# A change to a kernel

A Trainium2 kernel in raw Bass. Each change is traced through the code before it is run; then its result is given, and at the end why.

## The kernel

This version passes the check below. Parts that the changes do not touch are left out, as marked.

~~~python
from contextlib import ExitStack
import concourse.bass as bass
from concourse import mybir
ALU = mybir.AluOpType
ACT = mybir.ActivationFunctionType
F32 = mybir.dt.float32
F32R = mybir.dt.float32r
U32 = mybir.dt.uint32
AX_X = mybir.AxisListType.X
EPS = 1e-5
def build(nc, x, conv_w, class_emb, q_g, q_b, wq, kv_g, kv_b, wkv, proj_w, proj_b, gq_g, gq_b, gwq,
          gkv_g, gkv_b, gwkv, gproj_w, gproj_b, mod_w, mod_b, aWq, abq, aWk, abk, aWv, abv, rel,
          W1, b1, W2, b2, Wg, bg, out):
    B, CIN, IMG, _ = x.shape
    C = conv_w.shape[0]
    PS = conv_w.shape[2]
    P = 128
    KC = C // P
    GRID = IMG // PS
    CS = 3
    NW = (GRID // CS) ** 2
    NP = CS * CS
# ... lines 23 to 25 left out
    T = NW + 1
    H16 = rel.shape[0]
    DK = C // H16
    E, _, HID = W1.shape
    J = HID // P
# ... lines 31 to 33 left out
    K = CL * PS
# ... lines 35 to 48 left out
    BANKS = -(-T // 2)
    with ExitStack() as ctx:
        def sb(name, shape, dt=F32):
            return ctx.enter_context(nc.sbuf_tensor(name, shape, dt))
        def sem(name):
            return ctx.enter_context(nc.semaphore(name))
        psum = ctx.enter_context(nc.psum_tensor("psum", [P, 8, 512], F32))
        PATCH_BANK = (0, 1, 2)
        CONV_BANK = (3, 4)
        TURN_BANK = 5
        RESULT_BANK = (6, 7)
        XT_BANK = (4, 5, 6)
        HIDDEN_BANK = (0, 2)
        EXPERT_BANK = 4
        GATE_BANK = 7
        ident = sb("ident", [P, P])
        minus_half = sb("minus_half", [P, 16])
# ... lines 66 to 72 stand in the diff
        b1_cols = cols[:, 0:E * J].rearrange("p (e j) -> p e j", e=E)
        kvg_cols = cols[:, E * J:E * J + KC]
        kvb_cols = cols[:, E * J + KC:E * J + 2 * KC]
        row = {name: sb("row_" + name, [P, width]) for name, width in (
            ("q_g", C), ("q_b", C), ("proj_b", C), ("gkv_g", C), ("gkv_b", C), ("gproj_b", C), ("mod_b", C),
            ("class", C), ("qkv_b", 3 * C), ("bg", E))}
# ... lines 79 to 98 left out
        def sbt(name, shape, dt=F32):
            return tokenizer_memory.enter_context(nc.sbuf_tensor(name, shape, dt))
# ... lines 101 to 134 left out
        def sbs(name, shape, dt=F32):
            return start_memory.enter_context(nc.sbuf_tensor(name, shape, dt))
# ... lines 137 to 140 left out
        row["gq_g"] = sbs("row_gq_g", [P, C])
        row["gq_b"] = sbs("row_gq_b", [P, C])
# ... lines 143 to 148 left out
        w1_raw = sb("w1_raw", [P, KC, HID])
        w2_raw = sb("w2_raw", [P, J, C])
# ... lines 151 to 160 left out
        xt_f = sb("xt_f", [P, KC, TOK])
        xt_hi = sb("xt_hi", [P, KC, TOK], F32R)
        xt_lo = sb("xt_lo", [P, KC, TOK], F32R)
        g8 = sb("g8", [P, 6, T, E])
# ... lines 165 to 171 stand in the diff
        h_lo = sb("h_lo", [P, 2, TOK], F32R)
        fin = sb("fin", [P, T, C])
        first_loaded = sem("first_loaded")
        early_loaded = sem("early_loaded")
        wkv_loaded = sem("wkv_loaded")
        late_loaded = sem("late_loaded")
        lines_loaded = [sem(f"lines_loaded_{r}") for r in range(CS)]
        w1_loaded = sem("w1_loaded")
        w2_loaded = sem("w2_loaded")
        stored = sem("stored")
        ident_made = sem("ident_made")
        consts_made = sem("consts_made")
# ... lines 184 to 213 left out
        shifted = sem("shifted")
        exp_done = sem("exp_done")
# ... lines 216 to 230 left out
        xt_turned = sem("xt_turned")
        xt_split = sem("xt_split")
        gate_scored = sem("gate_scored")
# ... lines 234 to 239 stand in the diff
        w_lo_done = sem("w_lo_done")
        hidden_done = sem("hidden_done")
        relu_done = sem("relu_done")
        h_hi_done = sem("h_hi_done")
        h_split = sem("h_split")
        hidden_used = sem("hidden_used")
        acc_ready = sem("acc_ready")
# ... lines 247 to 256 left out
        def extras(s):
            found = [(kind, w) for w in range(NW) for kind, at in
                     (("query", QUERY), ("proj", PROJ), ("mod", MOD), ("gkv", GKV), ("qkv", QKV))
                     if s == NP * w + at]
# ... lines 261 to 280 left out
        def copied(kind, w, part=0):
            return result_order.index((kind, w, part)) + 1
        def slot_of(t):
            w, n = divmod(t, NP)
            return n // CS, ((w % 2) * CS + n % CS) * PS
        VAR_ORDER = [found for s in range(STEPS) for found in
                     [("class", 0)] * (s == CLASSQ - 1)
# ... lines 288 to 294 stand in the diff
        def pair_products(eng, w, own, a, b):
            if own:
                return eng.tensor_tensor(prod[:, 0:w + 1, :], akv[:, T - 1 - w:T, 0:C],
                                         aq[:, w, :].unsqueeze(1).broadcast_to([P, w + 1, C]), ALU.mult)
            return eng.tensor_tensor(prod[:, w + 1 + a:w + 1 + b, :], aq[:, a:b, :],
                                     akv[:, T - 1 - w, 0:C].unsqueeze(1).broadcast_to([P, b - a, C]), ALU.mult)
        def weigh_tokens(eng, i):
            return eng.tensor_tensor(att_prod[:, i].rearrange("p j (h d) -> p j h d", h=H16),
                                     akv[:, :, C:2 * C].rearrange("p j (h d) -> p j h d", h=H16),
                                     att_s[:, 1, i].rearrange("p h j -> p j h").unsqueeze(3).broadcast_to(
                                         [P, T, H16, DK]), ALU.mult)
        block = ctx.enter_context(nc.Block())
        @block.sync
        def _(sp):
            rows_of = x.rearrange("b c (r k) x -> r b c (k x)", k=PS)
            def load_lines(hy, r):
                sp.dma_start(lines[:, r].rearrange("p (c k) x -> p c (k x)", c=CIN),
                             rows_of[hy * CS + r]).then_inc(lines_loaded[r], 16)
            def load(dst, src, which):
                sp.dma_start(dst, src).then_inc(which, 16)
            load(conv_raw[:], conv_w.rearrange("(h o) c y x -> o h (c y x)", o=P), first_loaded)
            load(rows_in[0:E * J], b1.rearrange("e (j p) -> (e j) p", p=P), early_loaded)
            load(rows_in[E * J:E * J + KC], kv_g.rearrange("(k p) -> k p", p=P), early_loaded)
            load(rows_in[E * J + KC:E * J + 2 * KC], kv_b.rearrange("(k p) -> k p", p=P), early_loaded)
            load_lines(0, 0)
            load(wkv_raw[:], wkv.rearrange("(k p) n -> p k n", p=P), wkv_loaded)
            load_lines(0, 1)
            load_lines(0, 2)
            for name, src in (("class", class_emb), ("gq_g", gq_g), ("gq_b", gq_b), ("q_g", q_g), ("q_b", q_b),
                              ("proj_b", proj_b), ("gkv_g", gkv_g), ("gkv_b", gkv_b), ("gproj_b", gproj_b),
                              ("mod_b", mod_b), ("bg", bg)):
                load(row[name][:], src.partition_broadcast(P), late_loaded)
            for dst, src in ((gwq_sb[:], gwq), (wq_sb[:], wq), (proj_sb[:], proj_w), (gwkv_sb[:], gwkv),
                             (mod_sb[:], mod_w), (gproj_sb[:], gproj_w), (qkv_w[:, :, 0:C], aWq),
                             (qkv_w[:, :, C:2 * C], aWk), (qkv_w[:, :, 2 * C:3 * C], aWv), (wg_sb[:], Wg)):
                load(dst, src.rearrange("(k p) n -> p k n", p=P), late_loaded)
# ... lines 331 to 352 stand in the diff
            sp.wait_ge(stored, 16 * T)
        def piece(j):
            if j < J // 2:
                k, h = divmod(j, J // 2 // KC)
                wide = HID * KC // (J // 2)
                cut = slice(h * wide, (h + 1) * wide)
                return w1_raw[:, k, cut], lambda u: w1_hi[u][:, k, cut], lambda u: w1_lo[u][:, k, cut]
            a = (j - J // 2) * 2
            return w2_raw[:, a:a + 2, :], lambda u: w2_hi[u][:, a:a + 2, :], lambda u: w2_lo[u][:, a:a + 2, :]
        @block.scalar
        def _(act):
            act.wait_ge(cols_turned, 1)
            nc.scalar.activation(cols[:], psum[:, RESULT_BANK[0], 0:E * J + 2 * KC], ACT.Copy).then_inc(cols_copied, 1)
            act.wait_ge(conv_mean_made, 1)
            for k in range(NK):
                nc.scalar.activation(conv_hi[0:K, k, 0:C], psum[0:K, k, 0:C], ACT.Identity,
                                     bias=conv_mean[0:K, 1, k:k + 1]).then_inc(conv_hi_done, 1)
            def patch_highs(t):
                if t >= 2:
                    act.wait_ge(conv_done, t - 1)
                for g, (a, b) in enumerate(GROUPS):
                    act.wait_ge(patch_turned, 2 * t + g + 1)
                    nc.scalar.activation(patch_hi[0:K, t % 2, a:b, :],
                                         psum[0:K, PATCH_BANK[(2 * t + g) % 3], 0:(b - a) * P],
                                         ACT.Copy).then_inc(patch_hi_done, 1)
            def copy_centred(t):
                act.wait_ge(conv_done, t + 1)
                if t >= CEN_RING:
                    act.wait_ge(turned, turn_order.index(("kv", t - CEN_RING)) + 1)
                    act.wait_ge(sumsq_done, t - CEN_RING + 1)
                    act.wait_ge(red_summed, t - CEN_RING + 1)
                nc.scalar.activation(cen[:, t % CEN_RING, :], psum[:, CONV_BANK[t % 2], 0:CW], ACT.Copy).then_inc(cen_copied, 1)
            def copy_turned(item):
# ... lines 386 to 391 left out
                nc.scalar.activation(dst, psum[:, TURN_BANK, 0:C], ACT.Copy).then_inc(turn_copied, 1)
# ... lines 393 to 417 left out
            for s in range(STEPS):
                if s < NT:
                    patch_highs(s)
                if s == 0:
                    act.wait_ge(kv_bias_made, 1)
                    nc.scalar.activation(kv_bias[:], psum[:, RESULT_BANK[1], :], ACT.Copy).then_inc(kv_bias_copied, 1)
# ... lines 424 to 435 left out
                for w in range(NW):
                    if s == NP * w + SCORE + 2:
                        act.wait_ge(shifted, w + 1)
                        nc.scalar.activation(score[:, 2], score[:, 1], ACT.Exp).then_inc(exp_done, 1)
                if SPLIT0 <= s < SPLIT0 + J:
                    j = s - SPLIT0
                    act.wait_ge(w1_loaded if j < J // 2 else w2_loaded, 16)
                    raw, hi, _ = piece(j)
                    nc.scalar.activation(hi(0), raw, ACT.Copy).then_inc(w_hi_done, 1)
                if s == GATT:
                    act.wait_ge(shifted, NW + 1)
                    nc.scalar.activation(gscore[:, 2], gscore[:, 1], ACT.Exp).then_inc(exp_done, 1)
            act.wait_ge(shifted, NW + 2)
            nc.scalar.activation(att_s[:, 2], att_s[:, 1], ACT.Exp).then_inc(exp_done, 1)
            for n, i in enumerate(XT_ORDER):
                act.wait_ge(xt_turned, n + 1)
                src = psum[:, XT_BANK[n % 3], 0:C].rearrange("p (k t) -> p k t", k=KC)
                nc.scalar.activation(xt_hi[:, :, i * P:(i + 1) * P], src, ACT.Copy)
# ... lines 454 to 486 stand in the diff
            pe.wait_ge(first_loaded, 16)
            for k in range(NK):
                for h in range(KC):
                    last = nc.tensor.transpose(psum[0:K, k, h * P:(h + 1) * P],
                                               conv_raw[:, h, START[k] * PS:START[k] * PS + K], ident[:])
            last.then_inc(conv_w_turned, 1)
            pe.wait_ge(early_loaded, 16 * 3)
            n = E * J + 2 * KC
            nc.tensor.transpose(psum[:, RESULT_BANK[0], 0:n], rows_in[:], ident[0:n, 0:n]).then_inc(cols_turned, 1)
            def kv_bias_product():
                pe.wait_ge(kvb_widened, 1)
                pe.wait_ge(wkv_loaded, 16)
                for k in range(KC):
                    last = nc.tensor.matmul(psum[:, RESULT_BANK[1], :], kvb_wide[:, k, :], wkv_raw[:, k, :],
                                            start=(k == 0), stop=(k == KC - 1))
                last.then_inc(kv_bias_made, 1)
            def turn_patches(t):
                pe.wait_ge(patches_gathered, t + 1)
                for g, (a, b) in enumerate(GROUPS):
# ... lines 506 to 510 left out
                    for k in range(a, b):
                        last = nc.tensor.transpose(psum[0:K, bank, (k - a) * P:(k - a + 1) * P],
                                                   patches[:, t % 3, START[k] * PS:START[k] * PS + K], ident[:])
                    last.then_inc(patch_turned, 1)
            def convolve(t):
# ... lines 516 to 525 left out
                for m, (p, w) in enumerate(passes):
                    last = nc.tensor.matmul(dst, p, w, start=(m == 0), stop=(m == len(passes) - 1))
                last.then_inc(conv_done, 1)
            def turn(item):
# ... lines 530 to 559 left out
                for k in range(KC):
                    last = nc.tensor.transpose(psum[:, TURN_BANK, k * P:(k + 1) * P],
                                               src[:, k * P:(k + 1) * P], ident[:])
                last.then_inc(turned, 1)
            def project(kind, w, part):
# ... lines 565 to 591 left out
                for m, (p, m_w) in enumerate(passes):
                    last = nc.tensor.matmul(psum[:, bank, 0:width], p, m_w, start=(m == 0),
                                            stop=(m == len(passes) - 1))
                last.then_inc(projected, 1)
            for s in range(STEPS):
# ... lines 597 to 600 left out
                if s == CLASSQ:
                    pe.wait_ge(late_loaded, 16 * LATE)
# ... lines 603 to 614 left out
            for n, i in enumerate(PE_SUMS):
                if i in POOL_QUERIES:
                    pe.wait_ge(pool_valued, POOL_QUERIES.index(i) + 1)
                else:
                    pe.wait_ge(dve_valued, DVE_QUERIES.index(i) + 1)
                pe.wait_ge(token_done, T)
                nc.tensor.matmul(psum[:, n, 0:C], ident[:], hs[:, i, :], start=True, stop=False)
                for j in range(T):
                    last = nc.tensor.matmul(psum[:, n, 0:C], ident[:], att_prod[:, i, j, :], start=False,
                                            stop=(j == T - 1))
                last.then_inc(values_summed, 1)
            for n, i in enumerate(XT_ORDER):
# ... lines 627 to 630 left out
                for k in range(KC):
                    last = nc.tensor.transpose(psum[:, XT_BANK[n % 3], k * P:(k + 1) * P],
                                               h1[:, i, k * P:(k + 1) * P], ident[:])
                last.then_inc(xt_turned, 1)
            pe.wait_ge(xt_copied, T)
            for i in range(T):
                for k in range(KC):
                    last = nc.tensor.matmul(psum[:, GATE_BANK, i * E:(i + 1) * E],
                                            xt_f[:, k, i * P:(i + 1) * P], wg_sb[:, k, :],
# ... lines 640 to 648 stand in the diff
                          ((w1_hi[u][:, k, cut], xt_hi[:, k, :]), (w1_hi[u][:, k, cut], xt_lo[:, k, :]),
                           (w1_lo[u][:, k, cut], xt_hi[:, k, :]))]
                for m, (w, xt) in enumerate(passes):
                    for a in range(2):
# ... lines 653 to 665 stand in the diff
                              (h_lo[:, j % 2, cut], w2_hi[u][:, j, :]))
                    for m, (h, w) in enumerate(passes):
# ... lines 668 to 715 stand in the diff
            def link(ins):
                chain[0] += 1
                ins.then_inc(pool_chain, 1)
                pool.wait_ge(pool_chain, chain[0])
            link(nc.gpsimd.memset(ident[:], 0.0))
# ... lines 721 to 726 stand in the diff
            def power(dst, src, done):
                nc.gpsimd.tensor_tensor(dst, src, minus_half[:, 0:src.shape[1]], ALU.pow).then_inc(done, 1)
            def sum_reduced(t):
# ... lines 730 to 737 left out
            def gather_patches(t):
# ... lines 739 to 744 left out
                nc.gpsimd.tensor_scalar(patches[:, t % 3, :].rearrange("p (l x) -> p l x", x=PS),
                                        lines[:, r, :, col:col + PS], 1.0, 0.0, ALU.mult, ALU.add
# ... lines 747 to 749 left out
            for k in range(KC):
                last = nc.gpsimd.tensor_copy(kvb_wide[:, k, :], kvb_cols[:, k:k + 1].broadcast_to([P, P]))
            last.then_inc(kvb_widened, 1)
            for s in range(STEPS):
# ... lines 754 to 757 left out
                for w in range(NW):
                    at = s - NP * w
                    if at == RED:
                        pool.wait_ge(var_done, VAR_ORDER.index(("red", w)) + 1)
# ... lines 762 to 766 left out
                        if w == 0:
                            pool.wait_ge(late_loaded, 16 * LATE)
# ... lines 769 to 787 left out
                    if at == LOCAL:
                        pool.wait_ge(var_done, VAR_ORDER.index(("local", w)) + 1)
# ... lines 790 to 798 left out
                if s == CLASSQ - 1:
                    pool.wait_ge(var_done, VAR_ORDER.index(("class", 0)) + 1)
                    power(rs[:, NW:T], ve[:, NW:T], rstd_done)
                if SPLIT0 <= s < SPLIT0 + J:
                    j = s - SPLIT0
                    raw, hi, lo = piece(j)
                    pool.wait_ge(w_hi_done, j + 1)
                    nc.gpsimd.tensor_tensor(lo(0), raw, hi(0).bitcast(F32), ALU.subtract).then_inc(w_lo_done, 1)
            pool.wait_ge(probs_done, NW + 2)
            for i in POOL_QUERIES:
                weigh_tokens(nc.gpsimd, i).then_inc(pool_valued, 1)
            pool.wait_ge(var_done, VAR_ORDER.index("attention") + 1)
            power(rs[:, 1:T], ve[:, 1:T], rstd_done)
# ... lines 812 to 817 stand in the diff
            pool.wait_ge(var_done, VAR_ORDER.index("output") + 1)
            power(rs[:], ve[:], rstd_done)
        @block.vector
        def _(dve):
            chain = [0]
            def link(ins):
                chain[0] += 1
                return ins.then_inc(dve_chain, 1)
            def settle():
                dve.wait_ge(dve_chain, chain[0])
            V = nc.vector
            dve.wait_ge(conv_w_turned, 1)
            link(V.tensor_reduce(conv_mean[0:K, 0, :], psum[0:K, 0:NK, 0:C], AX_X, ALU.add))
            settle()
            V.tensor_scalar(conv_mean[0:K, 1, :], conv_mean[0:K, 0, :], -1.0 / C, None, ALU.mult
                            ).then_inc(conv_mean_made, 1)
            link(V.tensor_scalar(conv_mean[0:K, 0, :], conv_mean[0:K, 0, :], 1.0 / C, None, ALU.mult))
            dve.wait_ge(conv_mean_made, 1)
            settle()
            mean_twice = conv_mean[0:K, 0, :].unsqueeze(2).broadcast_to([K, NK, 2])
            link(V.tensor_copy(conv_hi[0:K, :, C:CW], mean_twice))
            settle()
            link(V.tensor_tensor(conv_lo[0:K, :, C:CW], mean_twice, conv_hi[0:K, :, C:CW].bitcast(F32), ALU.subtract))
            for k in range(NK):
                dve.wait_ge(conv_hi_done, k + 1)
                V.scalar_tensor_tensor(out=conv_lo[0:K, k, 0:C], in0=psum[0:K, k, 0:C],
                                       scalar=conv_mean[0:K, 1, k:k + 1], in1=conv_hi[0:K, k, 0:C].bitcast(F32),
                                       op0=ALU.add, op1=ALU.subtract).then_inc(conv_w_centred, 1)
# ... lines 846 to 849 left out
            def split_wkv():
# ... lines 851 to 855 left out
                for k in range(KC):
                    last = V.scalar_tensor_tensor(out=wkv_lo[:, k, :], in0=wkv_raw[:, k, :], scalar=kvg_cols[:, k:k + 1],
                                                  in1=wkv_hi[:, k, :].bitcast(F32), op0=ALU.mult, op1=ALU.subtract)
                last.then_inc(wkv_split, 1)
            def patch_lows(t):
                for g, (a, b) in enumerate(GROUPS):
                    dve.wait_ge(patch_hi_done, 2 * t + g + 1)
                    V.tensor_tensor(patch_lo[0:K, t % 2, a:b, :],
                                    psum[0:K, PATCH_BANK[(2 * t + g) % 3], 0:(b - a) * P].rearrange(
                                        "p (k t) -> p k t", t=P),
                                    patch_hi[0:K, t % 2, a:b, :].bitcast(F32), ALU.subtract).then_inc(patch_lo_done, 1)
            def turn_low(t):
                dve.wait_ge(turn_copied, turn_order.index(("kv", t)) + 1)
                V.tensor_tensor(turn_lo[:, t % 2, :], psum[:, TURN_BANK, 0:C], turn_hi[:, t % 2, :].bitcast(F32),
                                ALU.subtract).then_inc(turn_lo_done, 1)
# ... lines 871 to 890 left out
            def reduced_query(w):
                dve.wait_ge(rstd_done, VAR_ORDER.index(("red", w)) + 1)
# ... lines 893 to 896 left out
                V.tensor_tensor(redln[:], work[:], row["q_b"][:], ALU.add).then_inc(redln_done, 1)
# ... lines 898 to 908 left out
            def softmax_shift(w):
# ... lines 910 to 917 left out
                V.tensor_tensor(score[:, 1], score[:, 0], stat8[:, 0, :].unsqueeze(1).broadcast_to([P, NP, H8]),
                                ALU.subtract).then_inc(shifted, 1)
            def softmax_weights(w):
                dve.wait_ge(exp_done, w + 1)
# ... lines 922 to 928 left out
                V.tensor_tensor(probe[:, 1], probe[:, 0], rstd[:, w, 0:NP].unsqueeze(2).broadcast_to([P, NP, H8]),
                                ALU.mult).then_inc(probs_done, 1)
# ... lines 931 to 935 left out
            def sum_values(w, part):
                cut = slice(part * C // 2, (part + 1) * C // 2)
# ... lines 938 to 948 left out
            def score_pairs(w):
                dve.wait_ge(qkv_done, w + 1)
                first = max(0, w - POOL_PAIRS)
# ... lines 952 to 964 left out
            for s in range(STEPS):
# ... lines 966 to 973 left out
                if s == CLASSQ - 1:
                    dve.wait_ge(late_loaded, 16 * LATE)
                    layer_norm_stats(row["class"][:], NW)
                if s == CLASSQ:
                    dve.wait_ge(rstd_done, VAR_ORDER.index(("class", 0)) + 1)
                    layer_norm(class_ln[:], row["class"][:], NW, row["gq_g"][:], row["gq_b"][:], class_ln_done)
                for w in range(NW):
                    at = s - NP * w
                    if at == RED:
# ... lines 983 to 988 left out
                        V.tensor_scalar(var_eps[:, w, NP:NP + 1], sumsq[:, w, NP:NP + 1], 1.0 / (C * NP * NP), EPS,
                                        ALU.mult, ALU.add).then_inc(var_done, 1)
# ... lines 991 to 1020 left out
                    if at == LOCAL + 1:
                        dve.wait_ge(rstd_done, VAR_ORDER.index(("local", w)) + 1)
                        layer_norm(kvln[:], local[:, w % 2, :], w, row["gkv_g"][:], row["gkv_b"][:], kvln_done)
                    if at == TOKEN:
                        dve.wait_ge(result_copied, copied("mod", w))
                        V.tensor_tensor(hs[:, w, :], res[:, 1, :], row["mod_b"][:], ALU.add).then_inc(token_done, 1)
# ... lines 1027 to 1034 left out
                if s == GATT:
# ... lines 1036 to 1038 left out
                    V.tensor_tensor(gscore[:, 1], gscore[:, 0], gstat[:, 0, :].unsqueeze(1).broadcast_to([P, NW, H8]),
                                    ALU.subtract).then_inc(shifted, 1)
                    dve.wait_ge(exp_done, NW + 1)
# ... lines 1042 to 1045 left out
                    V.tensor_tensor(gprob[:], gscore[:, 2], gstat[:, 2, :].unsqueeze(1).broadcast_to([P, NW, H8]),
                                    ALU.mult).then_inc(probs_done, 1)
# ... lines 1048 to 1053 left out
                if s == CLASSO + 2:
# ... lines 1055 to 1057 left out
                    V.tensor_tensor(hs[:, NW, :], work[:], row["class"][:], ALU.add).then_inc(token_done, 1)
# ... lines 1059 to 1072 left out
            V.tensor_tensor(att_s[:, 1], att_s[:, 0], att_m[:, 0].unsqueeze(3).broadcast_to(over_keys),
                            ALU.subtract).then_inc(shifted, 1)
            dve.wait_ge(exp_done, NW + 2)
# ... lines 1076 to 1079 left out
            V.tensor_tensor(att_s[:, 1], att_s[:, 2], att_m[:, 2].unsqueeze(3).broadcast_to(over_keys),
                            ALU.mult).then_inc(probs_done, 1)
# ... lines 1082 to 1084 left out
            for n, i in enumerate(DVE_SUMS):
                dve.wait_ge(dve_valued, DVE_QUERIES.index(i) + 1)
# ... lines 1087 to 1093 left out
            def stats(i):
                if i in PE_SUMS:
                    dve.wait_ge(values_summed, PE_SUMS.index(i) + 1)
# ... lines 1097 to 1106 left out
            dve.wait_ge(rstd_done, VAR_ORDER.index("attention") + 1)
            for n, i in enumerate(XT_ORDER):
                if i == 0:
                    dve.wait_ge(rstd_done, VAR_ORDER.index("attention_last") + 1)
                V.tensor_scalar(h1[:, i, :], attended(i), mv[:, i, 0:1], rs[:, i:i + 1], ALU.subtract, ALU.mult
                                ).then_inc(h1_done, 1)
            for n, i in enumerate(XT_ORDER):
                dve.wait_ge(xt_copied, n + 1)
                V.tensor_tensor(xt_lo[:, :, i * P:(i + 1) * P],
                                psum[:, XT_BANK[n % 3], 0:C].rearrange("p (k t) -> p k t", k=KC),
                                xt_hi[:, :, i * P:(i + 1) * P].bitcast(F32), ALU.subtract).then_inc(xt_split, 1)
            def normalise(src, dst, which, done):
# ... lines 1119 to 1122 left out
                    link(V.bn_aggr(mv[:, i, :], bn[:, i, :]))
                settle()
                V.tensor_scalar(ve[:], mv[:, :, 1], EPS, None, ALU.add).then_inc(var_done, 1)
                dve.wait_ge(rstd_done, VAR_ORDER.index(which) + 1)
# ... lines 1127 to 1186 stand in the diff
                                                  scalar=gates[:, i, bass.ds(e, 1)], in1=acc[:, i, :],
                                                  op0=ALU.mult, op1=ALU.add)
# ... lines 1189 to 1226 stand in the diff
    "L0_tok_la_ln_kv_g", "L0_tok_la_ln_kv_b", "L0_tok_la_wkv", "L0_tok_la_proj_w", "L0_tok_la_proj_b",
    "L0_tok_ga_ln_q_g", "L0_tok_ga_ln_q_b", "L0_tok_ga_wq", "L0_tok_ga_ln_kv_g", "L0_tok_ga_ln_kv_b",
    "L0_tok_ga_wkv", "L0_tok_ga_proj_w", "L0_tok_ga_proj_b", "L0_tok_mod_w", "L0_tok_mod_b",
    "L0_attn_Wq", "L0_attn_bq", "L0_attn_Wk", "L0_attn_bk", "L0_attn_Wv", "L0_attn_bv", "L0_attn_rel_emb",
# ... lines 1231 to 1249 left out
~~~

## The check

Each version is built for the chip and then run in the instruction-level simulator with its race detector on. The run must end, and the outputs must be finite and agree with the reference within bounds. A version can fail by a data race, a semaphore race, a deadlock, NaN or inf, wrong values, a read of memory that it has not written, or a refusal by the build. The simulator fills memory that was never written with NaN and refuses most reads of bytes that still belong to an earlier tile.

## Change 1, to the kernel above

~~~diff
--- before.py
+++ after.py
@@ -66,7 +66,7 @@
         iota8i = sb("iota8i", [P, E], mybir.dt.int32)
         iota8 = sb("iota8", [P, E])
         wg_sb = sb("wg_sb", [P, KC, E])
-        b2_sb = sb("b2_sb", [E, C])
+        ones = sb("ones", [P, 1])
         qkv_w = sb("qkv_w", [P, KC, 3 * C])
         rows_in = sb("rows_in", [E * J + 2 * KC, P])
         cols = sb("cols", [P, E * J + 2 * KC])
@@ -165,7 +165,11 @@
         gt = sb("gt", [P, 10, T])
         top_at = sb("top_at", [P, T, E], U32)
         gates = sb("gates", [P, T, E])
-        gates_t = sb("gates_t", [E, T, P])
+        gates_t = sb("gates_t", [T * E, P])
+        b2_wide = sb("b2_wide", [T * E, T, C])
+        gate_sums = sb("gate_sums", [P, E])
+        order = sb("order", [1, 4, E])
+        table = sb("table", [1, E], mybir.dt.int32)
         acc = sb("acc", [P, T, C])
         h_f = sb("h_f", [P, 2, TOK])
         h_hi = sb("h_hi", [P, 2, TOK], F32R)
@@ -234,6 +238,10 @@
         gates_done = sem("gates_done")
         gates_turned = sem("gates_turned")
         gates_t_copied = sem("gates_t_copied")
+        gates_summed = sem("gates_summed")
+        table_made = sem("table_made")
+        b2_cleared = sem("b2_cleared")
+        b2_loaded = sem("b2_loaded")
         gate_bias_done = sem("gate_bias_done")
         gate_bias_used = sem("gate_bias_used")
         w_hi_done = sem("w_hi_done")
@@ -288,7 +296,10 @@
                      + [("red", w) for w in range(NW) if s == NP * w + RED]
                      + [("local", w) for w in range(NW) if s == NP * w + LOCAL]]
         VAR_ORDER += ["attention", "attention_last", "output"]
-        LATE = 26
+        FIRST = (E - 2, E - 1)
+        OTHERS = E - 2
+        COUNT = OTHERS
+        LATE = 25
         POOL_PAIRS = 3
         def pairs_step(w):
             return NP * w + QKVB + 1 if w < NW else CLASSO + 5
@@ -331,22 +342,29 @@
             for n, src in enumerate((abq, abk, abv)):
                 load(row["qkv_b"][:, n * C:(n + 1) * C], src.partition_broadcast(P), late_loaded)
             load(rel_rows[:], rel[:, 0:2 * T - 1].partition_broadcast(P), late_loaded)
-            load(b2_sb[:], b2, late_loaded)
             for r in range(CS):
                 sp.wait_ge(patches_gathered, NP + CS * r + CS)
                 load_lines(1, r)
             sp.wait_ge(patches_gathered, NT)
-            sp.dma_start(w1_raw[:], W1[0].rearrange("(k p) h -> p k h", p=P)).then_inc(w1_loaded, 16)
-            sp.dma_start(w2_raw[:], W2[0].rearrange("(j p) c -> p j c", p=P)).then_inc(w2_loaded, 16)
+            sp.dma_start(w1_raw[:], W1[FIRST[0]].rearrange("(k p) h -> p k h", p=P)).then_inc(w1_loaded, 16)
+            sp.dma_start(w2_raw[:], W2[FIRST[0]].rearrange("(j p) c -> p j c", p=P)).then_inc(w2_loaded, 16)
             w1_rows = W1.rearrange("e (k p) h -> e p k h", p=P)
             w2_rows = W2.rearrange("e (j p) c -> e p j c", p=P)
-            with sp.Fori(1, E) as e:
-                sp.wait_ge(w_lo_done, J * e - J // 2)
+            def load_expert(k, e):
+                sp.wait_ge(w_lo_done, J * k - J // 2)
                 sp.dma_start(w1_raw[:], w1_rows[bass.ds(e, 1)].rearrange("e p k h -> (e p) k h")
                              ).then_inc(w1_loaded, 16)
-                sp.wait_ge(w_lo_done, J * e)
+                sp.wait_ge(w_lo_done, J * k)
                 sp.dma_start(w2_raw[:], w2_rows[bass.ds(e, 1)].rearrange("e p j c -> (e p) j c")
                              ).then_inc(w2_loaded, 16)
+            load_expert(1, FIRST[1])
+            sp.wait_ge(b2_cleared, 1)
+            for i in range(T):
+                sp.dma_start(b2_wide[i * E:(i + 1) * E, i, :], b2).then_inc(b2_loaded, 16)
+            sp.wait_ge(table_made, 1)
+            pairs = sp.value_load(table[0:1, COUNT:COUNT + 1], min_val=1, max_val=OTHERS // 2)
+            with sp.Fori(0, 2 * pairs) as i:
+                load_expert(i + 2, sp.value_load(table[0:1, bass.ds(i, 1)], min_val=0, max_val=OTHERS - 1))
             for i in range(T):
                 sp.wait_ge(fin_done, i + 1)
                 sp.dma_start(out[:, i, :], fin[:, i, :]).then_inc(stored, 16)
@@ -454,33 +472,41 @@
                 nc.scalar.activation(xt_f[:, :, i * P:(i + 1) * P], src, ACT.Copy).then_inc(xt_copied, 1)
             act.wait_ge(shifted, NW + 3)
             nc.scalar.activation(g8[:, 2], g8[:, 1], ACT.Exp).then_inc(exp_done, 1)
-            act.wait_ge(shifted, NW + 4)
-            nc.scalar.activation(gt[:, 6], gt[:, 5], ACT.Exp).then_inc(exp_done, 1)
-            def relu(e, j):
-                act.wait_ge(hidden_done, J * e + j + 1)
+            def relu(k, e, j):
+                act.wait_ge(hidden_done, J * k + j + 1)
                 if j >= 2:
-                    act.wait_ge(h_split, J * e + j - 1)
+                    act.wait_ge(h_split, J * k + j - 1)
                 b = HIDDEN_BANK[j % 2]
                 nc.scalar.activation(h_f[:, j % 2, :].rearrange("p (a t) -> p a t", a=2),
                                      psum[:, b:b + 2, 0:HALF], ACT.Relu,
                                      bias=b1_cols[:, bass.ds(e, 1), j]).then_inc(relu_done, 1)
-            def split_high(e, u, j):
+            def split_high(k, u, j):
                 raw, hi, _ = piece(j)
                 if j == 0:
-                    act.wait_ge(w1_loaded, 16 * e + 16)
+                    act.wait_ge(w1_loaded, 16 * k + 16)
                 if j == J // 2:
-                    act.wait_ge(w2_loaded, 16 * e + 16)
+                    act.wait_ge(w2_loaded, 16 * k + 16)
                 nc.scalar.activation(hi(u), raw, ACT.Copy).then_inc(w_hi_done, 1)
-            def expert(e, u, more):
+            def pair_exp():
+                act.wait_ge(shifted, NW + 4)
+                nc.scalar.activation(gt[:, 6], gt[:, 5], ACT.Exp).then_inc(exp_done, 1)
+            def expert(k, e, u, more=True, beside=lambda j: None):
                 for j in range(J):
-                    relu(e, j)
+                    beside(j)
+                    relu(k, e, j)
                     if more:
-                        split_high(e + 1, 1 - u, j)
-            with act.Fori(0, E // 2 - 1) as i:
-                expert(2 * i, 0, True)
-                expert(2 * i + 1, 1, True)
-            expert(E - 2, 0, True)
-            expert(E - 1, 1, False)
+                        split_high(k + 1, 1 - u, j)
+            def expert_at(i):
+                return act.value_load(table[0:1, bass.ds(i, 1)], min_val=0, max_val=OTHERS - 1)
+            expert(0, FIRST[0], 0, beside=lambda j: pair_exp() if j == 3 else None)
+            expert(1, FIRST[1], 1)
+            act.wait_ge(table_made, 1)
+            pairs = act.value_load(table[0:1, COUNT:COUNT + 1], min_val=1, max_val=OTHERS // 2)
+            with act.Fori(0, pairs - 1) as i:
+                expert(2 * i + 2, expert_at(2 * i), 0)
+                expert(2 * i + 3, expert_at(2 * i + 1), 1)
+            expert(2 * pairs, expert_at(2 * pairs - 2), 0)
+            expert(2 * pairs + 1, expert_at(2 * pairs - 1), 1, more=False)
         @block.tensor
         def _(pe):
             pe.wait_ge(ident_made, 1)
@@ -640,9 +666,9 @@
                                             start=(k == 0), stop=(k == KC - 1))
             last.then_inc(gate_scored, 1)
             pe.wait_ge(xt_split, T)
-            def hidden(e, u, j):
+            def hidden(n_slot, u, j):
                 if j >= 2:
-                    pe.wait_ge(relu_done, J * e + j - 1)
+                    pe.wait_ge(relu_done, J * n_slot + j - 1)
                 b = HIDDEN_BANK[j % 2]
                 cut = slice(j * P, (j + 1) * P)
                 passes = [(w, xt) for k in range(KC) for w, xt in
@@ -653,13 +679,13 @@
                         last = nc.tensor.matmul(psum[:, b + a, 0:HALF], w, xt[:, a * HALF:(a + 1) * HALF],
                                                 start=(m == 0), stop=(m == len(passes) - 1))
                 last.then_inc(hidden_done, 1)
-            def outer(e, u, j):
-                pe.wait_ge(h_split, J * e + j + 1)
+            def outer(n_slot, u, j):
+                pe.wait_ge(h_split, J * n_slot + j + 1)
                 if j == 0:
-                    pe.wait_ge(w_lo_done, J * e + J)
+                    pe.wait_ge(w_lo_done, J * n_slot + J)
                 for i in range(T):
                     if j == 0 and i % 2 == 0:
-                        pe.wait_ge(acc_ready, BANKS * e + i // 2 + 1)
+                        pe.wait_ge(acc_ready, BANKS * n_slot + i // 2 + 1)
                     dst = psum[:, EXPERT_BANK + i // 2, (i % 2) * C:(i % 2 + 1) * C]
                     cut = slice(i * P, (i + 1) * P)
                     passes = ((h_hi[:, j % 2, cut], w2_hi[u][:, j, :]), (h_hi[:, j % 2, cut], w2_lo[u][:, j, :]),
@@ -668,48 +694,49 @@
                         last = nc.tensor.matmul(dst, h, w, start=(j == 0 and m == 0 and i % 2 == 0),
                                                 stop=(j == J - 1 and m == 2), skip_group_check=True)
                 last.then_inc(hidden_used, 1)
-            def turn_gates(tiles):
-                for i in tiles:
-                    last = nc.tensor.transpose(psum[0:E, GATE_BANK, (i % 4) * P:(i % 4 + 1) * P], gates[:, i, :],
-                                               ident[:])
-                last.then_inc(gates_turned, 1)
             def second_bias(tiles):
-                for i in tiles:
-                    last = nc.tensor.matmul(psum[:, GATE_BANK, (i % 2) * C:(i % 2 + 1) * C], gates_t[:, i, :],
-                                            b2_sb[:], start=True, stop=True, skip_group_check=True)
-                last.then_inc(gate_bias_done, 1)
+                cut = slice(tiles[0], tiles[-1] + 1)
+                nc.tensor.matmul(psum[:, GATE_BANK, 0:len(tiles) * C], gates_t[:],
+                                 b2_wide[:, cut, :].rearrange("r t c -> r (t c)"),
+                                 start=True, stop=True).then_inc(gate_bias_done, 1)
             def beside(n):
-                if n == 1:
-                    pe.wait_ge(gates_done, 1)
-                    turn_gates(range(0, 4))
-                if n == 3:
+                if n == 5:
+                    pe.wait_ge(gates_done, 2)
+                    nc.tensor.matmul(psum[0:1, GATE_BANK, 0:E], ones[:], gate_sums[:], start=True, stop=True
+                                     ).then_inc(gates_summed, 1)
+                if n == 7:
+                    pe.wait_ge(table_made, 1)
+                    nc.tensor.transpose(psum[0:T * E, GATE_BANK, 0:P], gates.rearrange("p t e -> p (t e)"), ident[:]
+                                        ).then_inc(gates_turned, 1)
+                if n == J + 2:
+                    pe.wait_ge(b2_loaded, 16 * T)
                     pe.wait_ge(gates_t_copied, 1)
-                    turn_gates(range(4, T))
-                if n == 5:
-                    pe.wait_ge(gates_t_copied, 2)
                     second_bias(range(0, 2))
-                if n == 7:
+                if n == J + 4:
                     pe.wait_ge(gate_bias_used, 1)
                     second_bias(range(2, 4))
-                if n == J + 3:
+                if n == J + 6:
                     pe.wait_ge(gate_bias_used, 2)
                     second_bias(range(4, T))
-            def expert(e, u, more=True, beside=lambda j: None):
+            def expert(k, u, more=True, beside=lambda j: None):
                 for j in range(1, J):
-                    hidden(e, u, j)
-                    outer(e, u, j - 1)
+                    hidden(k, u, j)
+                    outer(k, u, j - 1)
                     beside(j)
                 if more:
-                    pe.wait_ge(w_lo_done, J * e + J + J // 2)
-                    hidden(e + 1, 1 - u, 0)
-                outer(e, u, J - 1)
+                    pe.wait_ge(w_lo_done, J * k + J + J // 2)
+                    hidden(k + 1, 1 - u, 0)
+                outer(k, u, J - 1)
             pe.wait_ge(w_lo_done, J // 2)
             hidden(0, 0, 0)
-            with pe.Fori(0, E // 2 - 1) as i:
-                expert(2 * i, 0)
-                expert(2 * i + 1, 1)
-            expert(E - 2, 0, beside=beside)
-            expert(E - 1, 1, more=False, beside=lambda j: beside(J + j))
+            expert(0, 0, beside=beside)
+            expert(1, 1, beside=lambda j: beside(J + j))
+            pairs = pe.value_load(table[0:1, COUNT:COUNT + 1], min_val=1, max_val=OTHERS // 2)
+            with pe.Fori(0, pairs - 1) as i:
+                expert(2 * i + 2, 0)
+                expert(2 * i + 3, 1)
+            expert(2 * pairs, 0)
+            expert(2 * pairs + 1, 1, more=False)
         @block.gpsimd
         def _(pool):
             chain = [0]
@@ -721,6 +748,7 @@
             nc.gpsimd.affine_select(out=ident[:], in_=ident[:], compare_op=ALU.not_equal, fill=1.0, base=0,
                                     pattern=[[-1, P]], channel_multiplier=1).then_inc(ident_made, 1)
             nc.gpsimd.memset(minus_half[:], -0.5)
+            nc.gpsimd.memset(ones[:], 1.0)
             nc.gpsimd.iota(iota8i[:], pattern=[[1, E]], base=0, channel_multiplier=0).then_inc(consts_made, 1)
             pool.wait_ge(consts_made, 1)
             nc.gpsimd.tensor_copy(iota8[:], iota8i[:]).then_inc(consts_made, 1)
@@ -812,6 +840,7 @@
             pool.wait_ge(var_done, VAR_ORDER.index("attention_last") + 1)
             power(rs[:, 0:1], ve[:, 0:1], rstd_done)
             pool.wait_ge(h1_done, T)
+            nc.gpsimd.memset(b2_wide[:], 0.0).then_inc(b2_cleared, 1)
             for b in range(BANKS):
                 cut = slice(2 * b, min(2 * b + 2, T))
                 nc.gpsimd.tensor_copy(acc[:, cut, :], h1[:, cut, :]).then_inc(acc_ready, 1)
@@ -1127,60 +1156,91 @@
                 for i in range(T):
                     V.tensor_scalar(dst[:, i, :], src[:, i, :], mv[:, i, 0:1], rs[:, i:i + 1], ALU.subtract, ALU.mult
                                     ).then_inc(done, 1)
-            dve.wait_ge(gate_scored, 1)
             per_token = [P, T, E]
-            link(V.tensor_tensor(g8[:, 0], psum[:, GATE_BANK, 0:T * E].rearrange("p (t e) -> p t e", e=E),
-                                 row["bg"][:].unsqueeze(1).broadcast_to(per_token), ALU.add))
-            settle()
-            link(V.tensor_reduce(gt[:, 0], g8[:, 0], AX_X, ALU.max))
-            settle()
-            V.tensor_tensor(g8[:, 1], g8[:, 0], gt[:, 0].unsqueeze(2).broadcast_to(per_token), ALU.subtract
-                            ).then_inc(shifted, 1)
-            dve.wait_ge(exp_done, NW + 3)
-            link(V.tensor_reduce(gt[:, 1], g8[:, 2], AX_X, ALU.add))
-            settle()
-            link(V.reciprocal(gt[:, 2], gt[:, 1]))
-            settle()
-            link(V.tensor_tensor(g8[:, 3], g8[:, 2], gt[:, 2].unsqueeze(2).broadcast_to(per_token), ALU.mult))
-            settle()
-            for i in range(T):
-                link(V.max(g8[:, 4, i], g8[:, 3, i]))
-            settle()
-            for i in range(T):
-                link(V.max_index(top_at[:, i], g8[:, 4, i], g8[:, 3, i]))
-            V.tensor_tensor(gt[:, 5], g8[:, 4, :, 1], g8[:, 4, :, 0], ALU.subtract).then_inc(shifted, 1)
-            settle()
-            link(V.tensor_copy(gt[:, 3:5], top_at[:, :, 0:2].rearrange("p t k -> p k t")))
-            dve.wait_ge(exp_done, NW + 4)
-            link(V.tensor_scalar(gt[:, 7], gt[:, 6], 1.0, None, ALU.add))
-            settle()
-            link(V.reciprocal(gt[:, 8], gt[:, 7]))
-            settle()
-            link(V.tensor_tensor(gt[:, 9], gt[:, 6], gt[:, 8], ALU.mult))
-            settle()
-            dve.wait_ge(consts_made, 2)
-            for i in range(T):
-                for k in range(2):
+            def gate_logits():
+                dve.wait_ge(gate_scored, 1)
+                link(V.tensor_tensor(g8[:, 0], psum[:, GATE_BANK, 0:T * E].rearrange("p (t e) -> p t e", e=E),
+                                     row["bg"][:].unsqueeze(1).broadcast_to(per_token), ALU.add))
+                settle()
+                link(V.tensor_reduce(gt[:, 0], g8[:, 0], AX_X, ALU.max))
+                settle()
+                V.tensor_tensor(g8[:, 1], g8[:, 0], gt[:, 0].unsqueeze(2).broadcast_to(per_token), ALU.subtract
+                                ).then_inc(shifted, 1)
+            def gate_probs():
+                dve.wait_ge(exp_done, NW + 3)
+                link(V.tensor_reduce(gt[:, 1], g8[:, 2], AX_X, ALU.add))
+                settle()
+                link(V.reciprocal(gt[:, 2], gt[:, 1]))
+                settle()
+                link(V.tensor_tensor(g8[:, 3], g8[:, 2], gt[:, 2].unsqueeze(2).broadcast_to(per_token), ALU.mult))
+                settle()
+                for i in range(T):
+                    link(V.max(g8[:, 4, i], g8[:, 3, i]))
+                settle()
+            def gate_choice():
+                for i in range(T):
+                    link(V.max_index(top_at[:, i], g8[:, 4, i], g8[:, 3, i]))
+                V.tensor_tensor(gt[:, 5], g8[:, 4, :, 1], g8[:, 4, :, 0], ALU.subtract).then_inc(shifted, 1)
+                settle()
+                link(V.tensor_copy(gt[:, 3:5], top_at[:, :, 0:2].rearrange("p t k -> p k t")))
+            def pair_softmax():
+                dve.wait_ge(exp_done, NW + 4)
+                link(V.tensor_scalar(gt[:, 7], gt[:, 6], 1.0, None, ALU.add))
+                settle()
+                link(V.reciprocal(gt[:, 8], gt[:, 7]))
+                settle()
+                link(V.tensor_tensor(gt[:, 9], gt[:, 6], gt[:, 8], ALU.mult))
+                settle()
+                dve.wait_ge(consts_made, 2)
+            def spread_gate(k):
+                for i in range(T):
                     link(V.tensor_scalar(g8[:, 5 * (1 - k), i], iota8[:], gt[:, 3 + k, i:i + 1], gt[:, 8 + k, i:i + 1],
                                          ALU.is_equal, ALU.mult))
-            settle()
-            V.tensor_tensor(gates[:], g8[:, 0], g8[:, 5], ALU.add).then_inc(gates_done, 1)
-            dve.wait_ge(gates_done, 1)
-            def split_hidden(e, j, first=False):
-                dve.wait_ge(relu_done, J * e + j + 1)
+            def join_gates():
+                settle()
+                V.tensor_tensor(gates[:], g8[:, 0], g8[:, 5], ALU.add).then_inc(gates_done, 1)
+                dve.wait_ge(gates_done, 1)
+                V.tensor_reduce(gate_sums[:], gates.rearrange("p t e -> p e t"), AX_X, ALU.add
+                                ).then_inc(gates_done, 1)
+            def make_table():
+                BIG = float(E)
+                link(V.memset(order[0:1, 0, :], -1.0))
+                settle()
+                link(V.tensor_scalar(order[0:1, 0, 0:OTHERS], iota8[0:1, 0:OTHERS], -1.0, BIG - 1, ALU.mult, ALU.add))
+                dve.wait_ge(gates_summed, 1)
+                link(V.tensor_scalar(order[0:1, 1, :], psum[0:1, GATE_BANK, 0:E], 0.0, BIG, ALU.is_gt, ALU.mult))
+                settle()
+                link(V.tensor_tensor(order[0:1, 0, 0:OTHERS], order[0:1, 0, 0:OTHERS], order[0:1, 1, 0:OTHERS], ALU.add))
+                settle()
+                link(V.max(order[0:1, 2, :], order[0:1, 0, :]))
+                settle()
+                link(V.tensor_scalar(order[0:1, 1, :], order[0:1, 2, :], BIG, BIG, ALU.is_ge, ALU.mult))
+                link(V.tensor_scalar(order[0:1, 3, :], order[0:1, 2, :], -1.0, BIG - 1, ALU.mult, ALU.add))
+                settle()
+                link(V.tensor_tensor(order[0:1, 3, 0:OTHERS], order[0:1, 3, 0:OTHERS], order[0:1, 1, 0:OTHERS], ALU.add))
+                link(V.tensor_scalar(order[0:1, 3, COUNT:COUNT + 1], order[0:1, 1, 2:3], 1.0 / BIG, 1.0, ALU.mult, ALU.add))
+                for at in range(4, OTHERS, 2):
+                    settle()
+                    link(V.scalar_tensor_tensor(out=order[0:1, 3, COUNT:COUNT + 1], in0=order[0:1, 1, at:at + 1],
+                                                scalar=1.0 / BIG, in1=order[0:1, 3, COUNT:COUNT + 1],
+                                                op0=ALU.mult, op1=ALU.add))
+                settle()
+                V.tensor_copy(table[0:1, :], order[0:1, 3, :]).then_inc(table_made, 1)
+            def split_hidden(k, j, first=False):
+                dve.wait_ge(relu_done, J * k + j + 1)
                 if j != 1 and not (j == 0 and first):
-                    dve.wait_ge(hidden_used, J * e + j - 1)
+                    dve.wait_ge(hidden_used, J * k + j - 1)
                 V.tensor_copy(h_hi[:, j % 2, :], h_f[:, j % 2, :]).then_inc(h_hi_done, 1)
-                dve.wait_ge(h_hi_done, J * e + j + 1)
+                dve.wait_ge(h_hi_done, J * k + j + 1)
                 V.tensor_tensor(h_lo[:, j % 2, :], h_f[:, j % 2, :], h_hi[:, j % 2, :].bitcast(F32), ALU.subtract
                                 ).then_inc(h_split, 1)
-            def split_low(e, u, j):
+            def split_low(k, u, j):
                 raw, hi, lo = piece(j)
-                dve.wait_ge(w_hi_done, J * e + j + 1)
+                dve.wait_ge(w_hi_done, J * k + j + 1)
                 V.tensor_tensor(lo(u), raw, hi(u).bitcast(F32), ALU.subtract).then_inc(w_lo_done, 1)
-            def add_expert(e):
-                dve.wait_ge(hidden_used, J * e + J)
-                dve.wait_ge(acc_ready, BANKS * e + BANKS)
+            def add_expert(k, e):
+                dve.wait_ge(hidden_used, J * k + J)
+                dve.wait_ge(acc_ready, BANKS * k + BANKS)
                 for i in range(T):
                     last = V.scalar_tensor_tensor(out=acc[:, i, :],
                                                   in0=psum[:, EXPERT_BANK + i // 2, (i % 2) * C:(i % 2 + 1) * C],
@@ -1189,38 +1249,55 @@
                     if i % 2 == 1 or i == T - 1:
                         last.then_inc(acc_ready, 1)
             def beside(n):
-                if n in (2, 4):
-                    dve.wait_ge(gates_turned, n // 2)
-                    a, b = (0, 4) if n == 2 else (4, T)
-                    V.tensor_copy(gates_t[:, a:b, :], psum[0:E, GATE_BANK, 0:(b - a) * P].rearrange(
-                        "e (i t) -> e i t", t=P)).then_inc(gates_t_copied, 1)
-                if n in (6, J + 1, J + 5):
-                    r = (6, J + 1, J + 5).index(n)
+                if n == 1:
+                    gate_probs()
+                if n == 2:
+                    gate_choice()
+                if n == 3:
+                    pair_softmax()
+                    spread_gate(0)
+                if n == 4:
+                    spread_gate(1)
+                    join_gates()
+                if n == 6:
+                    make_table()
+                if n == J + 1:
+                    dve.wait_ge(gates_turned, 1)
+                    V.tensor_copy(gates_t[:], psum[0:T * E, GATE_BANK, 0:P]).then_inc(gates_t_copied, 1)
+                if n in (J + 3, J + 5, J + 7):
+                    r = (J + 3, J + 5, J + 7).index(n)
                     a, b = 2 * r, min(2 * r + 2, T)
                     dve.wait_ge(gate_bias_done, r + 1)
-                    dve.wait_ge(acc_ready, BANKS * (E - 2 + n // J) + BANKS)
+                    dve.wait_ge(acc_ready, BANKS * 2)
                     V.tensor_tensor(acc[:, a:b, :], psum[:, GATE_BANK, 0:(b - a) * C].rearrange("p (i c) -> p i c", c=C),
                                     acc[:, a:b, :], ALU.add).then_inc(gate_bias_used, 1)
-                if n in (7, J + 7):
-                    dve.wait_ge(gate_bias_used, 1 if n == 7 else BANKS)
-            def expert(e, u, more=True, beside=lambda j: None):
+                if n == J + 7:
+                    dve.wait_ge(gate_bias_used, BANKS)
+            def expert(k, e, u, more=True, beside=lambda j: None):
                 if more:
-                    split_low(e + 1, 1 - u, 0)
+                    split_low(k + 1, 1 - u, 0)
                 for j in range(1, J):
-                    split_hidden(e, j)
+                    split_hidden(k, j)
                     if more:
-                        split_low(e + 1, 1 - u, j)
+                        split_low(k + 1, 1 - u, j)
                     beside(j)
                 if more:
-                    split_hidden(e + 1, 0)
-                add_expert(e)
+                    split_hidden(k + 1, 0)
+                add_expert(k, e)
+            def expert_at(i):
+                return dve.value_load(table[0:1, bass.ds(i, 1)], min_val=0, max_val=OTHERS - 1)
+            gate_logits()
             split_hidden(0, 0, first=True)
-            with dve.Fori(0, E // 2 - 1) as i:
-                expert(2 * i, 0)
-                expert(2 * i + 1, 1)
-            expert(E - 2, 0, beside=beside)
-            expert(E - 1, 1, more=False, beside=lambda j: beside(J + j))
-            dve.wait_ge(acc_ready, BANKS * E + BANKS)
+            expert(0, FIRST[0], 0, beside=beside)
+            expert(1, FIRST[1], 1, beside=lambda j: beside(J + j))
+            dve.wait_ge(table_made, 1)
+            pairs = dve.value_load(table[0:1, COUNT:COUNT + 1], min_val=1, max_val=OTHERS // 2)
+            with dve.Fori(0, pairs - 1) as i:
+                expert(2 * i + 2, expert_at(2 * i), 0)
+                expert(2 * i + 3, expert_at(2 * i + 1), 1)
+            expert(2 * pairs, expert_at(2 * pairs - 2), 0)
+            expert(2 * pairs + 1, expert_at(2 * pairs - 1), 1, more=False)
+            dve.wait_ge(acc_ready, 2 * BANKS * pairs + 3 * BANKS)
             normalise(acc, fin, "output", fin_done)
 _INS = [
     "x", "L0_tok_conv_w", "L0_tok_class_emb", "L0_tok_la_ln_q_g", "L0_tok_la_ln_q_b", "L0_tok_la_wq",
~~~

### Trace

1. Hunks in order.
 - `b2_sb` goes, `ones` [P,1] comes.
 - `gates_t` becomes [T*E, P]; `b2_wide`, `gate_sums`, `order` and `table` are new.
 - Four semaphores are new: `gates_summed`, `table_made`, `b2_cleared`, `b2_loaded`.
 - `FIRST`, `OTHERS` and `COUNT` appear; `LATE` is 25.
 - SP loads the two FIRST experts, then `b2_wide`, then the experts listed in `table`.
 - ACT moves the pair exponential into slot 0; its loops take a slot number k and an expert e.
 - PE adds a sum over partitions, one transpose of all gates, and wide bias matmuls in GATE_BANK.
 - Pool sets `ones` and clears `b2_wide`.
 - DVE spreads the gate work over slot 0, builds `table`, and in slot 1 copies the gates and adds the bias into `acc`.

2. Sizes. `second_bias` ranges end at `range(4, T)` and `NW` is a square plus one, so T=5 and BANKS=3. `iota8` and `V.max` give E=8. Two C columns share a 512-word bank and `HIDDEN_BANK` spans 0 to 3, so C=256 is taken; J=8 is taken from `beside` reaching 7 and J+7. Then FIRST=(6,7), OTHERS=6, COUNT=6. Space: -1024 -2048 +5120 and about 200 bytes gives roughly +2.2 KiB per partition; the total cannot be formed from the printed lines.

3. Is LATE=25 the right count? There are 11 row loads, 10 weights, 3 qkv biases and `rel_rows`: 25. With b2 it was 26. Closed.

4. Is `ones` finished before PE reads it? Pool issues `memset(ones[:], 1.0)` with no increment, then iota with `consts_made`, then the copy with the second. DVE waits `consts_made` 2 in `pair_softmax`; PE waits `gates_done` 2 after that. Each Q7 core serves the same 16 partitions in both instructions and goes through them in turn, and iota completes only when all eight cores have drained their writes. The wait on 2 therefore covers the memset.

5. Slot 0, PE against DVE and ACT, for a deadlock.
 - DVE runs `gate_logits` first, raising `shifted` to NW+3; ACT's exponential for it stands before its `expert(0...)`.
 - DVE n=2 raises `shifted` to NW+4 after `split_low(1,1,2)`, which needs w_hi 11, done by ACT at j=2. ACT's `pair_exp` is at j=3, ahead of `relu(0,3)`. DVE at j=3 waits relu 4, then exp NW+4. No cycle.
 - PE j=5 waits `gates_done` 2, raised at DVE n=4; DVE j=4 needs relu 5 and hidden_used 3, given by PE at j=4 and j=3.
 - DVE n=6 waits `gates_summed` 1 from PE n=5. PE n=7 waits `table_made` 1 from DVE n=6, whose relu 7 and hidden_used 5 come from PE j=6 and j=5.

6. Gate arithmetic after the split into functions: is any settle lost? `gt[:, 3:5]` is linked at the end of `gate_choice`, and `pair_softmax` settles three times before `spread_gate` reads it. `gt[:, 9]` is settled before use. `join_gates` settles before the add, and the reduction waits `gates_done` 1. Links stay outside the Fori bodies, so `chain[0]` remains true.

7. Does `make_table` give the right list? Row 0 for e=0..5 is 7-e, plus 8 where the gate sum is above 0; places 6 and 7 are -1. A used expert has 15-e (10..15), an unused one 7-e (2..7). `V.max` over 8 sorts downward. Row 1 is 8 where the value is at least 8. Row 3 is 7-v: e-8 for used, e for unused; adding row 1 gives e in both cases. COUNT is 1 + (third used) + (fifth used) = the pair count, 1 to 3. The write of place 6 and the add over 0:6 are disjoint, and both inputs are settled. Integers convert exactly. Can a chosen gate be zero? The second weight is exp(d)/(1+exp(d)) with d in [-1,0], so no; unchosen gates are exact zeros. An odd count brings in one distinct unused expert with weight 0.

8. GATE_BANK (7) order. The sum writes [0:1, 0:8] after `gate_logits` has read the scores. The transpose waits `table_made`, behind DVE's read of the sums. DVE n=J+1 waits `gates_turned`, and PE n=J+2 waits `gates_t_copied`. `second_bias` writes 512, 512 and 256 columns, each within one bank, with the next waiting `gate_bias_used`. No two engines meet there, and each matmul has `start=True`.

9. `b2_wide`: who fills it? Pool clears all 40 partitions, then SP after `b2_cleared` sends five blocks to partitions 8i..8i+7, row i. PE waits 16*5 = 80, the full count. Row (t e) of `gates_t` matches partition t*8+e, so tile i picks exactly b2 weighted by its own gates. SP reaches this after `load_expert(1, 7)`, whose waits on w_lo 4 and 8 Pool's split steps satisfy. Could the memset fall on reused tokenizer memory? It stands behind `h1_done` T, the same wait that guards `acc`, and `h1` follows PE's `values_summed` and ACT's exponentials. The allocation lines are left out in part.

10. Slot 1. DVE n=J+3 waits gate_bias_done 1 and acc_ready 6 (Pool 3 + slot 0's 3). PE J+4 waits gate_bias_used 1, J+6 waits 2; DVE J+5 and J+7 supply and follow. `gate_bias_used` 3 is awaited before `add_expert(1, ...)`, so the in-place sums on `acc` do not overlap.

11. Loads and loops. SP's i=0 loads slot 2 after w_lo 12, w2 after 16, both from DVE in slot 0; ACT's `split_high(2,...)` waits w1_loaded 48. With pairs=3, SP makes 6 trips (slots 2..7); ACT, PE and DVE loop 2 trips (slots 2..5), then 6 and 7. With pairs=1 those loops would have to make no trips, so that slots 2 and 3 remain. Last acc_ready: 3+3(2·pairs+2) = 6·pairs+9, equal to `2 * BANKS * pairs + 3 * BANKS`. Buffer halves keep u = k mod 2.

12. Is `table` read too early? SP, ACT and DVE wait `table_made`; PE waited at n=7, before its `value_load`. Indices go up to 5, or COUNT=6, inside 8. Whether the builder takes register loop bounds and `gates.rearrange` on the handle, the Trainium skill does not say; nothing printed contradicts them.

13. Weighing: no data or semaphore race was found, counts agree for two and three pairs, and the list arithmetic holds. What remains is unseen space and builder handling of dynamic bounds. The riskiest new access is the table-driven `load_expert` index, closed by `sp.wait_ge(table_made, 1)`. The forecast is a pass.

Verdict before the run: it passes the check (chance of passing: 77 in 100).

### Result

The version passed the check.

## Why change 1 passed

A near version deadlocked:

~~~text
DeadlockException: Deadlock detected!
simulate(): machine quiescent with 23 timeline(s) still parked — deadlock:
  core 0 I-106: parked on SemWait { wait: SyncWait { sync_type: semaphore, id: 166, ant_name: Some("table_made"), wait_mode: sem_ge_imm, wait_value: Some(1), wait_reg: None }, receive_overhead_ns: 0 }
  core 0 I-3084: parked on SemWait { wait: SyncWait { sync_type: semaphore, id: 176, ant_name: Some("h_split"), wait_mode: sem_ge_imm, wait_value: Some(1), wait_reg: None }, receive_overhead_ns: 12 }
[cut]
~~~

From that version to this one:

~~~diff
--- before.py
+++ after.py
@@ -473,6 +473,4 @@
             act.wait_ge(shifted, NW + 3)
             nc.scalar.activation(g8[:, 2], g8[:, 1], ACT.Exp).then_inc(exp_done, 1)
-            act.wait_ge(shifted, NW + 4)
-            nc.scalar.activation(gt[:, 6], gt[:, 5], ACT.Exp).then_inc(exp_done, 1)
             def relu(k, e, j):
                 act.wait_ge(hidden_done, J * k + j + 1)
@@ -490,6 +488,10 @@
                     act.wait_ge(w2_loaded, 16 * k + 16)
                 nc.scalar.activation(hi(u), raw, ACT.Copy).then_inc(w_hi_done, 1)
-            def expert(k, e, u, more=True):
+            def pair_exp():
+                act.wait_ge(shifted, NW + 4)
+                nc.scalar.activation(gt[:, 6], gt[:, 5], ACT.Exp).then_inc(exp_done, 1)
+            def expert(k, e, u, more=True, beside=lambda j: None):
                 for j in range(J):
+                    beside(j)
                     relu(k, e, j)
                     if more:
@@ -497,5 +499,5 @@
             def expert_at(i):
                 return act.value_load(table[0:1, bass.ds(i, 1)], min_val=0, max_val=OTHERS - 1)
-            expert(0, FIRST[0], 0)
+            expert(0, FIRST[0], 0, beside=lambda j: pair_exp() if j == 3 else None)
             expert(1, FIRST[1], 1)
             act.wait_ge(table_made, 1)
~~~

The place most easily broken is slot 0's ring between ACT and DVE. `gate_choice()` raises `shifted` to NW+4 only in DVE's `beside(2)`, after `split_hidden(0, 0, first=True)`, which waits `relu_done` 1.

In the near version ACT waited `shifted` NW+4 before `expert(0, FIRST[0], 0)`, hence before `relu(0, FIRST[0], 0)`. DVE then waits for relu 1 and ACT for DVE's later increment: a cycle. The message fits: I-3084 waits `h_split` 1, which DVE never raises (likely PE's `outer(0, 0, 0)`), and I-106 waits `table_made` 1 (likely SP). The ACT/DVE pair itself is not in the printed part.

This version moves the wait into `pair_exp()`, run through `beside=lambda j: pair_exp() if j == 3 else None`. ACT has by then issued relus 1 to 3 and `split_high` up to `w_hi_done` 11, all that DVE needs from ACT's slot 0 to reach n=2. DVE needs the exponential only in `pair_softmax()` at n=3, after relu 4, which ACT issues next. In the kernel before the change DVE did the gate work up to `gates` before `split_hidden(0, 0, first=True)`, so the early ACT wait was safe.

The rule comes from the code: each engine's stream meets its waits in order.

On a chip. No chip run of this version is shown, and a pass in the simulator leaves that open.

The trace in hindsight. The forecast was right. Step 5 decided it: it placed `pair_exp` at j=3 and followed relu, `w_hi_done` and `hidden_used` through n=6; those counts recompute, as do 25 loads, 80, 48 and 6·pairs+9.

Step 2 is false in "`NW` is a square plus one": `NW = (GRID // CS) ** 2` is a square and T = NW + 1 is the square plus one. T=5 still follows. Step 5 is loose in saying that PE gives relu 5 and relu 7: `relu_done` is ACT's increment, and PE gives only the `hidden_done` that ACT waits for; the order it draws still holds.

Steps 2 and 9 rest partly on inferred sizes or left-out allocation lines. The pass settles step 12's doubt about register loop bounds and `gates.rearrange`, and step 2's space. Step 13 named the table index as riskiest; the near run shows the ACT wait was at least as fragile.

To carry over. When gate work on one engine is moved into an expert slot, check every other engine's wait on its results: a wait left ahead of that slot's first relu closes a cycle if the moved work stands behind a wait for that relu.
